# A change to a kernel

A Trainium2 kernel in Tile. Each change is traced through the code before it is run; then its result is given, and at the end why.

## The inputs

From the reference program:

~~~python
kernel_name = 'mk_gnn_preln_d1_gnn_r8_42dbf4'
_drawn_inputs = setup_inputs
def setup_inputs(seed: int=0):
    np.random.seed(seed)
    _w = jnp.asarray
    def _rec_inputs():
        import jax
        import jax.numpy as jnp
        _gk = jax.random.key(seed)
        x = -0.0003713 + 1 * jax.random.normal(jax.random.fold_in(_gk, 1), (12500, 128), jnp.float32)
        src = jax.random.randint(jax.random.fold_in(_gk, 2), (200000,), 0, 12500, jnp.int32)
        dst = jax.random.randint(jax.random.fold_in(_gk, 3), (200000,), 0, 12500, jnp.int32)
        _o = jnp.argsort(dst, stable=True)
        src = src[_o]
        dst = dst[_o]
        edge_weight = jax.random.uniform(jax.random.fold_in(_gk, 12), (200000,), jnp.float32, 0.0, 0.999999)
        return (x, src, dst, edge_weight)
    x, src, dst, edge_weight = _rec_inputs()
    def _L0_gnn_setup():
        import jax
        import jax.numpy as jnp
        import numpy as np
        N = 12500
        D = 128
        M = 200000
        TOPK = 16
        DECAY_LAMBDA = 1.0
        key = jax.random.key(seed)
        ks = jax.random.split(key, 7)
        scale = 1.0 / np.sqrt(D)
        return {'node_feats': jax.random.normal(ks[0], (N, D), jnp.float32), 'edge_index': jax.random.randint(ks[1], (2, M), 0, N, dtype=jnp.int64), 'edge_dt': jax.random.uniform(ks[2], (M,), jnp.float32), 'W_self': jax.random.normal(ks[3], (D, D), jnp.float32) * scale, 'W_msg': jax.random.normal(ks[4], (D, D), jnp.float32) * scale, 'W_Q': jax.random.normal(ks[5], (D, D), jnp.float32) * scale, 'W_K': jax.random.normal(ks[6], (D, D), jnp.float32) * scale}
    _L0_gnn_all = _L0_gnn_setup()
    _L0_gnn_in = {k: v for k, v in _L0_gnn_all.items() if k in ('W_self', 'W_msg', 'W_Q', 'W_K')}
    del _L0_gnn_all
    return {'x': x, 'src': src, 'dst': dst, 'edge_weight': edge_weight, 'L0_gnn_W_self': _L0_gnn_in['W_self'], 'L0_gnn_W_msg': _L0_gnn_in['W_msg'], 'L0_gnn_W_Q': _L0_gnn_in['W_Q'], 'L0_gnn_W_K': _L0_gnn_in['W_K']}
def setup_inputs(seed=0):
    import zlib
    import numpy as np
    out = dict(_drawn_inputs(seed))
    spreads = {}
    factors = {}
    for name, (base, spread) in spreads.items():
        noise = np.random.default_rng([zlib.crc32(name.encode()), seed]).standard_normal(out[name].shape)
        drawn = base * np.exp(spread * noise) if base else spread * noise
        out[name] = jnp.asarray(drawn.astype(out[name].dtype))
    for name, factor in factors.items():
        out[name] = (out[name] * factor).astype(out[name].dtype)
    return out
~~~

## The kernel

This version passes the check below. Parts that the changes do not touch are left out, as marked.

~~~python
import math
from contextlib import ExitStack
import concourse.bass as bass
import concourse.tile as tile
from concourse import mybir
from concourse.bass import ds
from concourse.masks import make_identity
from concourse._compat import with_exitstack
F32 = mybir.dt.float32
BF16 = mybir.dt.bfloat16
I32 = mybir.dt.int32
U32 = mybir.dt.uint32
AF = mybir.ActivationFunctionType
OP = mybir.AluOpType
AX = mybir.AxisListType
SP = mybir.EngineType.SP
PSUM = bass.MemoryType.PSUM
P = 128
TOPK = 16
EPS = 1e-5
NEG = -(2.0 ** 120)
FLOOR = -(2.0 ** 119)
GC = 14
NJ = GC + 1
KM = 40
WN = 40
HALO = 64
TAIL = 4
XT = 1024
RAW = 4
def largest_divisor(n, most):
    return max(d for d in range(1, most + 1) if n % d == 0)
PRE = 16
STEP = 8
WW = STEP * (NJ - 1) + WN
assert WW >= PRE + P
def lead(j):
    return STEP * j - PRE
def bc(ap, n):
    return ap.unsqueeze(2).to_broadcast([ap.shape[0], ap.shape[1], n])
def upper(ap):
    return ap.bitcast(BF16).rearrange("p (n two) -> p n two", two=2)[:, :, 1]
def bm(ap, n):
    return ap.unsqueeze(1).to_broadcast([ap.shape[0], n, ap.shape[1]])
# ... lines 45 to 57 left out
):
    nc = tc.nc
    N, D = x.shape
    (M,) = src.shape
    assert D == P and N >= XT and M < 1 << 24
    NT = -(-N // P)
    LAST = N - (NT - 1) * P
    CH = -(-M // P)
    G = -(-CH // GC)
    assert G > TAIL + 2
    EG = GC * P
    CPR = GC
    RW = CPR * P
    RR = -(-CH // CPR)
    RF = M // RW
    REM = M - RF * RW
    assert RR == G and RR <= P and RF > 1 and (REM == 0 or REM >= P)
    CW = GC * (G + 1)
    assert CW >= RR * CPR
    const = ctx.enter_context(tc.tile_pool(name="const", bufs=1))
    dram = ctx.enter_context(tc.tile_pool(name="dram", bufs=1, space=bass.MemoryType.DRAM))
    psum = ctx.enter_context(tc.tile_pool(name="psum", bufs=1, space=PSUM))
    h_tab = dram.tile([N + P, D], F32, name="h_tab")
    x_end = dram.tile([XT + P, D], F32, name="x_end")
    def bank(tag, bufs):
        return psum.tile([P, 512], F32, tag=tag, bufs=bufs, name=tag)
    ident = const.tile([P, P], F32, name="ident")
    ones = const.tile([P, 1], F32, name="ones")
    onerow = const.tile([1, P], F32, name="onerow")
    zrow = const.tile([1, WW], BF16, name="zrow")
    alz = [const.tile([P, NJ * (WW + STEP)], F32, name=f"alz{i}") for i in range(2)]
    sl1 = [const.tile([P, NJ, KM + 1], F32, name=f"sl1{i}") for i in range(2)]
    slots = const.tile([P, KM], F32, name="slots")
    nvec = const.tile([P, 1], F32, name="nvec")
    minus = const.tile([P, 1], F32, name="minus")
    rel = const.tile([RR, RW + P], BF16, name="rel")
    a_qk = const.tile([P, P], F32, name="a_qk")
    wselfT = const.tile([P, P], F32, name="wselfT")
    wmsgT = const.tile([P, P], F32, name="wmsgT")
    idx_all = const.tile([P, CW], I32, name="idx_all")
    dec_all = const.tile([P, CW], F32, name="dec_all")
    pd = const.tile([P, 32, G], BF16, name="pd")
    dlw = pd[:, 16:16 + NJ, :].rearrange("e j g -> e g j")
    minus_at = const.tile([32, 2, NJ, KM], BF16, name="minus_at")
    idxo = const.tile([P, TAIL], I32, name="idxo")
    row_i = const.tile([1, 2, G], I32, name="row_i")
    any_i = const.tile([1, 1], I32, name="any_i")
    uns = const.tile([1, 1], F32, name="uns")
    rows_pool = ctx.enter_context(tc.tile_pool(name="rows", bufs=1))
    chunks = [min(NJ, CH - GC * g) for g in range(G)]
    own = [min(GC, CH - GC * g) for g in range(G)]
    T = [{} for _ in range(G)]
    def gather(g, j0, j1, index, table=h_tab):
        if j0 == 0:
            T[g]["hs"] = rows_pool.tile([P, GC, D], F32, name="hs", bufs=8)
        for j in range(j0, j1):
            nc.gpsimd.indirect_dma_start(
                out=T[g]["hs"][:, j, :], out_offset=None, in_=table[0:N, :],
                in_offset=bass.IndirectOffsetOnAxis(ap=index(j), axis=0))
    PASSES = 6
    slowly = range(20, G - 2, PASSES)
    AT_A_TIME = -(-P // PASSES)
    AT_ONCE = 8
    def gather_at_once(g, table):
        gather(g, 0, own[g], lambda j: idx_all[:, GC * g + j:GC * g + j + 1], table)
    def let_go(g, k):
        j0, j1 = 2 * k, min(2 * k + 2, own[g] - (g in slowly))
        if j0 >= j1:
            return
        if k == 0:
            T[g]["ix"] = rows_pool.tile([P, GC], I32, name="ix", bufs=7)
        ix = T[g]["ix"]
        nc.vector.tensor_copy(ix[:, j0:j1], idx_all[:, GC * g + j0:GC * g + j1])
        gather(g, j0, j1, lambda j: ix[:, j:j + 1])
    def row_stats(pool, rows, n, name, between=lambda: None):
        st = pool.tile([rows.shape[0], n, 6], F32, bufs=1, name=f"st{name}")
        for t in range(n):
            if t == 3:
                between()
            nc.vector.bn_stats(st[:, t, :], rows[:, t, :])
        (m0, v0), (m1, v1) = ((st[:, :, k], st[:, :, k + 1]) for k in (1, 4))
        sm = pool.tile([rows.shape[0], n], F32, bufs=1, name=f"sm{name}")
        dm = pool.tile([rows.shape[0], n], F32, bufs=1, name=f"dm{name}")
        rs = pool.tile([rows.shape[0], n], F32, bufs=1, name=f"rs{name}")
        nc.vector.tensor_sub(dm, m0, m1)
        nc.vector.tensor_add(sm, m0, m1)
        nc.vector.scalar_tensor_tensor(dm, dm, D / 4.0, dm, op0=OP.mult, op1=OP.mult)
        nc.vector.tensor_add(rs, v0, v1)
        nc.vector.tensor_add(rs, rs, dm)
        nc.vector.tensor_scalar(rs, rs, 1.0 / D, EPS, op0=OP.mult, op1=OP.add)
        nc.scalar.sqrt(rs, rs)
        return rs, sm
    def normed(rows, n0, n1, rs, sm):
        if n0 == 0:
            nc.vector.reciprocal(rs, rs)
            nc.vector.scalar_tensor_tensor(sm, sm, -0.5, rs, op0=OP.mult, op1=OP.mult)
        for t in range(n0, n1):
            nc.scalar.activation(rows[:, t, :], rows[:, t, :], AF.Relu, bias=sm[:, t:t + 1],
                                 scale=rs[:, t:t + 1])
    def raw_stats(g):
        T[g]["raw"] = row_stats(rows_pool, T[g]["hs"], own[g], f"r{g % 2}")
    def raw_normed(g):
        normed(T[g]["hs"], 0, own[g], *T[g]["raw"])
    def raw_begun(g):
        normed(T[g]["hs"], 0, 1, *T[g]["raw"])
    def raw_finished(g, part):
        rows, (rs, sm) = T[g]["hs"], T[g]["raw"]
        if part < 3:
            normed(rows, 1 + 3 * part, 4 + 3 * part, rs, sm)
            return
        for t in range(10, own[g]):
            nc.vector.tensor_scalar(rows[:, t, :], rows[:, t, :], rs[:, t:t + 1], sm[:, t:t + 1],
                                    op0=OP.mult, op1=OP.add)
            nc.vector.tensor_scalar(rows[:, t, :], rows[:, t, :], 0.0, None, op0=OP.max)
    w0 = rows_pool.tile([P, NJ], F32, name="w0")
    zpad = rows_pool.tile([P, D], F32, name="zpad")
    later = []
    order = ctx.enter_context(ExitStack())
    order.enter_context(tc.manual_schedule())
    HP = largest_divisor(N, P)
    HT = N // HP
    sizes, left = [], HT
    for n in (5, 10, 20, 25, 25, 15):
        sizes.append(min(n, left))
        left -= sizes[-1]
    sizes = [n for n in sizes + [left] if n]
    cuts = [(a, b) for a, b in ((0, HP - HP % 16), (HP - HP % 16, HP)) if a < b]
    by_part = lambda a: a[0:N, :].rearrange("(p t) d -> p t d", t=HT)
    with tc.tile_pool(name="edges", bufs=1) as ep, ExitStack() as stage:
        prep = stage.enter_context(tc.tile_pool(name="prep", bufs=1))
        RL = HALO + RW
        src_r = ep.tile([RR, RL], I32, name="src_r")
        h0 = src_r.bitcast(F32)
        h1 = ep.tile([RR, RL], F32, name="h1")
        dst_r = ep.tile([RR, RL + P], I32, name="dst_r")
        ew_r = ep.tile([RR, RW], F32, name="ew_r")
        b_i = ep.tile([1, G], I32, name="b_i")
        bad = ep.tile([P, 4], F32, name="bad")
        row = ep.tile([1, 4, G + 1], F32, name="row")
        ws = [ep.tile([P, P], F32, name=f"w{k}_sb") for k in range(4)]
        def sixteens(a, b):
            m = b - (b - a) % 16
            return [(p, q) for p, q in ((a, m), (m, b)) if p < q]
        def load_rows(t, a):
            for p0, p1 in sixteens(0, RF):
                nc.sync.dma_start(t[p0:p1, 0:RW], a[p0 * RW:p1 * RW].rearrange("(p c) -> p c", c=RW))
            if REM:
                nc.sync.dma_start(t[RF:RF + 1, 0:REM], a[RF * RW:M].rearrange("(p c) -> p c", p=1))
                nc.sync.dma_start(t[RF:RF + 1, REM:RW], a[0:RW - REM].rearrange("(p c) -> p c", p=1))
        def to_columns(rows, lo, put):
            for j0 in range(0, CPR, 4):
                j1 = min(j0 + 4, CPR)
                pt = bank("q", 3)
                for j in range(j0, j1):
                    nc.tensor.transpose(pt[:, (j - j0) * RR:(j - j0 + 1) * RR],
                                        rows[:, lo + j * P:lo + (j + 1) * P], ident[0:RR, 0:RR])
                put(lambda t: t[:, j0:j1, :],
                    pt[:, 0:(j1 - j0) * RR].rearrange("e (j p) -> e j p", p=RR))
        load_rows(src_r, src)
        xs, t = [], 0
        for i, n in enumerate(sizes):
            xg = prep.tile([HP, n, D], F32, name=f"xg{i}")
            for a, b in cuts:
                nc.sync.dma_start(xg[a:b], by_part(x)[a:b, t:t + n, :])
            xs.append((t, n, xg))
            t += n
        for t, w in zip(ws, (w_q, w_k, w_self, w_msg)):
            nc.sync.dma_start(t, w)
        nc.sync.dma_start(b_i[:, 1:G], bass.AP(dst.tensor, dst.offset + EG - 1, [[EG, 1], [EG, G - 1]]))
        make_identity(nc, ident)
        nc.gpsimd.iota(slots, pattern=[[1, KM]], base=0, channel_multiplier=0,
                       allow_small_or_imprecise_dtypes=True)
        nc.gpsimd.iota(nvec, pattern=[[0, 1]], base=0, channel_multiplier=1,
                       allow_small_or_imprecise_dtypes=True)
        jj, eq = (alz[0][0:32, NJ * KM * k:NJ * KM * (k + 1)].rearrange("p (j k) -> p j k", k=KM) for k in range(2))
        nc.gpsimd.iota(jj, pattern=[[1, NJ], [0, KM]], base=0, channel_multiplier=0,
                       allow_small_or_imprecise_dtypes=True)
        nc.gpsimd.iota(dst_r, pattern=[[1, RL + P]], base=1 << 21, channel_multiplier=0)
        nc.gpsimd.memset(dst_r[0:1, 0:HALO], -1)
        nc.sync.dma_start(dst_r[0:1, HALO:], dst[0:RW + P].rearrange("(p c) -> p c", p=1))
        k = RF if REM else RF - 1
        for p0, p1 in sixteens(1, k):
            nc.sync.dma_start(dst_r[p0:p1, :],
                              bass.AP(dst.tensor, dst.offset + p0 * RW - HALO, [[RW, p1 - p0], [1, RL + P]]))
        nc.sync.dma_start(dst_r[k:k + 1, 0:HALO + M - k * RW], dst[k * RW - HALO:M].rearrange("(p c) -> p c", p=1))
        load_rows(ew_r, ew)
        nc.gpsimd.memset(alz[1], 0.0)
        nc.vector.memset(ones, 1.0)
        nc.vector.memset(onerow, 1.0)
        nc.vector.memset(zrow, 0.0)
# ... lines 248 to 252 left out
        for k in (15, 31):
            nc.vector.memset(pd[:, k, :], 1.0)
        nc.vector.memset(pd[:, GC:NJ, G - 1:G], 0.0)
        nc.vector.memset(dec_all[:, RR * CPR:CW], 0.0)
        nc.vector.tensor_scalar(minus, nvec, -1.0, None, op0=OP.mult)
        kk = ep.tile([32, 3], F32, name="kk")
        for w in range(2):
            nc.vector.tensor_scalar(kk[:, 0:1], nvec[0:32, :], -16.0 * w, None, op0=OP.add)
            nc.vector.tensor_scalar(kk[:, 1:2], kk[:, 0:1], 15.0, None, op0=OP.is_equal)
            nc.vector.tensor_scalar(eq, jj, kk[:, 0:1], None, op0=OP.is_equal)
            nc.vector.scalar_tensor_tensor(minus_at[:, w, :, :], bm(slots[0:32, :], NJ), kk[:, 1:2], eq,
                                           op0=OP.mult, op1=OP.subtract)
        src_f = src_r.bitcast(F32)[:, 0:RW]
        nc.vector.tensor_copy(src_f[:, 0:4 * P], src_r[:, 0:4 * P])
        nc.vector.tensor_copy(src_f[:, 4 * P:], src_r[:, 4 * P:RW])
        by_chunk = lambda t: t[:, 0:RR * CPR].rearrange("e (p j) -> e j p", j=CPR)
        to_columns(src_f, 0, lambda at, p: nc.vector.tensor_copy(at(by_chunk(idx_all)), p))
        for g in range(RAW):
            gather_at_once(g, x)
        stat = {0: row_stats(prep, xs[0][2], sizes[0], "x0")}
        def finish(i):
            t0, n, xg = xs[i]
            normed(xg, 0, n, *stat[i])
            for a, b in cuts:
                nc.sync.dma_start(by_part(h_tab)[a:b, t0:t0 + n, :], xg[a:b])
        for i in range(len(xs)):
            if i + 1 < len(xs):
                stat[i + 1] = row_stats(prep, xs[i + 1][2], sizes[i + 1], f"x{i + 1}", lambda: finish(i))
            else:
                finish(i)
        for j in range(NJ):
            nc.vector.memset(w0[:, j:j + 1], float(lead(j)))
        nc.vector.memset(alz[0], 0.0)
        for k in range(2):
            nc.vector.memset(sl1[k][:, :, KM:], 1.0)
        for g in range(2):
            raw_stats(g)
        pw = bank("s", 1)
        nc.tensor.matmul(pw[:, 0:P], lhsT=ws[0], rhs=ws[1], start=True, stop=True)
        nc.tensor.transpose(pw[:, P:2 * P], ws[2], ident)
        nc.tensor.transpose(pw[:, 2 * P:3 * P], ws[3], ident)
        nc.scalar.mul(a_qk, pw[:, 0:P], 1.0 / math.sqrt(D))
        nc.scalar.copy(wselfT, pw[:, P:2 * P])
        nc.scalar.copy(wmsgT, pw[:, 2 * P:3 * P])
        first, used, count = row[:, 0, 0:G], row[:, 1, 0:G], row[:, 2, 0:G]
        nc.vector.tensor_scalar(row[:, 0, 1:G], b_i[:, 1:G], 1.0, None, op0=OP.add)
        nc.vector.tensor_copy(used, first)
        nc.vector.tensor_sub(count, row[:, 0, 1:G + 1], first)
        nc.vector.tensor_scalar(row[:, 1, 0:G - TAIL], row[:, 0, 0:G - TAIL], float(N - P), None, op0=OP.min)
        nc.vector.tensor_copy(row_i[:, 0, :], used)
        nc.vector.tensor_scalar(row[:, 3, 0:TAIL], row[:, 0, G - TAIL:G], float(-(N - XT)), 0.0,
                                op0=OP.add, op1=OP.max)
        nc.vector.tensor_copy(row_i[:, 1, G - TAIL:G], row[:, 3, 0:TAIL])
        let_go(RAW, 0)
        pb = bank("s", 1)
        nc.tensor.matmul(pb[:, 0:G], lhsT=onerow, rhs=used, start=True, stop=True)
        nc.tensor.matmul(pb[:, G:2 * G], lhsT=onerow, rhs=count, start=True, stop=True)
        dst_f = dst_r.bitcast(F32)
        nc.vector.tensor_copy(dst_f, dst_r)
        let_go(RAW, 1)
        nc.vector.tensor_scalar(rel, dst_f[:, HALO:], dst_f[:, HALO - 1:HALO], 1.0, op0=OP.subtract, op1=OP.subtract)
        let_go(RAW, 2)
        raw_normed(0)
        nc.vector.memset(h0[:, 0:1], 0.0)
        nc.vector.tensor_tensor(h0[:, 1:RL], dst_f[:, 1:RL], dst_f[:, 0:RL - 1], op=OP.is_equal)
        let_go(RAW, 3)
        nc.vector.tensor_tensor_scan(h1, h0, h0, 0.0, op0=OP.mult, op1=OP.add)
        let_go(RAW, 4)
        raw_normed(1)
        bb = rows_pool.tile([P, 2, G], F32, name="bb")
        nc.vector.tensor_copy(bb, pb[:, 0:2 * G].rearrange("p (a g) -> p a g", a=2))
        for j0 in range(0, NJ, 4):
            j1 = min(j0 + 4, NJ)
            pt = bank("q", 3)
            for j in range(j0, j1):
                nc.tensor.matmul(pt[:, (j - j0) * RR:(j - j0 + 1) * RR], lhsT=rel[:, j * P:(j + 1) * P],
                                 rhs=upper(ident[0:RR, 0:RR]), start=True, stop=True)
            nc.vector.tensor_tensor(pd[:, 16 + j0:16 + j1, :],
                                    pt[:, 0:(j1 - j0) * RR].rearrange("e (j g) -> e j g", g=RR),
                                    bc(w0[:, j0:j1], RR), op=OP.subtract)
        to_columns(h1, HALO, lambda at, p: nc.scalar.copy(at(pd), p))
        nc.scalar.copy(pd[:, GC:NJ, 0:G - 1], pd[:, 0:1, 1:G])
        to_columns(ew_r, 0, lambda at, p: nc.scalar.activation(at(by_chunk(dec_all)), p, AF.Exp, scale=-1.0))
        let_go(RAW, 5)
        nc.vector.scalar_tensor_tensor(h0[:, HALO:RL], dst_f[:, HALO - 1:RL - 1], 0.0, dst_f[:, HALO:RL],
                                       op0=OP.add, op1=OP.is_gt, accum_out=bad[0:RR, 1:2])
        flags = ep.tile([1, 4], F32, name="flags")
        nc.vector.tensor_reduce(flags[:, 0:1], count, axis=AX.X, op=OP.max)
        nc.vector.tensor_scalar(flags[:, 0:1], flags[:, 0:1], float(P), None, op0=OP.is_gt)
        nc.vector.tensor_scalar(flags[:, 1:2], row[:, 0, G - TAIL:G - TAIL + 1], float(N - XT), None, op0=OP.is_lt)
        nc.vector.tensor_scalar(flags[:, 2:3], row[:, 0, G - TAIL - 1:G - TAIL], float(N - P), None, op0=OP.is_gt)
        nc.vector.tensor_reduce(bad[0:1, 3:4], flags[:, 0:3], axis=AX.X, op=OP.add)
        ends = rel.rearrange("g (j p) -> g j p", p=P)
        lo, hi = ends[:, :, 0], ends[:, :, P - 1]
        at_most = ep.tile([RR, 2], F32, name="at_most")
        below, out_of = (ep.tile([RR, NJ], F32, name=f"out_of{k}") for k in range(2))
        nc.vector.tensor_scalar(at_most[:, 0:1], dst_f[:, HALO - 1:HALO], -1.0, float(N - 2), op0=OP.mult, op1=OP.add)
        nc.vector.tensor_copy(at_most[:, 1:2], rel[:, EG - 1:EG])
        nc.vector.tensor_tensor(at_most[:, 0:1], at_most[:, 0:1], at_most[:, 1:2], op=OP.min)
        nc.vector.tensor_scalar(out_of, hi, at_most[:, 0:1], None, op0=OP.min)
        nc.vector.tensor_tensor(out_of, out_of, w0[0:RR, :], op=OP.subtract)
        nc.vector.tensor_scalar(out_of, out_of, WN - 0.5, None, op0=OP.is_gt)
        nc.vector.tensor_scalar(below, lo, 0.0, None, op0=OP.max)
        nc.vector.tensor_tensor(below, below, w0[0:RR, :], op=OP.subtract)
        nc.vector.scalar_tensor_tensor(out_of, below, 0.0, out_of, op0=OP.is_lt, op1=OP.max)
        nc.vector.tensor_scalar(below, lo, at_most[:, 0:1], None, op0=OP.is_le)
        nc.vector.scalar_tensor_tensor(out_of, out_of, 1.0, below, op0=OP.mult, op1=OP.mult,
                                       accum_out=bad[0:RR, 2:3])
        badc = rows_pool.tile([P, 4], F32, name="badc")
        nc.vector.tensor_copy(badc, bad)
        let_go(RAW, 6)
        t0 = ep.tile([P, TAIL], F32, name="t0")
        t1 = ep.tile([P, TAIL], F32, name="t1")
        nc.vector.tensor_scalar(t0, bb[:, 1, G - TAIL:G], nvec, float(1 << 20), op0=OP.is_le, op1=OP.mult)
        nc.vector.tensor_scalar(t1, bb[:, 0, G - TAIL:G], nvec, None, op0=OP.add)
        nc.vector.tensor_add(t1, t1, t0)
        nc.vector.tensor_copy(idxo, t1)
    def all_checked():
        pb = bank("x", 1)
        nc.tensor.matmul(pb[0:1, 0:4], lhsT=ones, rhs=badc, start=True, stop=True)
        total = rows_pool.tile([1, 1], F32, name="total")
        nc.vector.tensor_reduce(total, pb[0:1, 0:4], axis=AX.X, op=OP.add)
        nc.vector.tensor_scalar(any_i, total, 1.0, None, op0=OP.min)
        nc.vector.tensor_scalar(uns, pb[0:1, 1:2], 1.0, None, op0=OP.min)
# ... lines 377 to 381 left out
    def to_out(pool, po, hT_cols, agg, rden, x_t):
        agn = pool.tile([P, D], F32, name="agn")
        nc.scalar.activation(agn, agg, AF.Copy, scale=rden)
        nc.tensor.transpose(po[:, 0:P], agn, ident)
        aggT = pool.tile([P, P], F32, name="aggT")
        nc.scalar.copy(aggT, po[:, 0:P])
        nc.tensor.matmul(po[:, P:2 * P], lhsT=hT_cols, rhs=wselfT, start=True, stop=False)
        nc.tensor.matmul(po[:, P:2 * P], lhsT=aggT, rhs=wmsgT, start=False, stop=True)
        o = pool.tile([P, D], F32, name="o")
        nc.vector.scalar_tensor_tensor(o, po[:, P:2 * P], 0.0, x_t, op0=OP.max, op1=OP.add)
        return o
    def softmax_rest(pool, v16):
        top = pool.tile([P, 1], F32, name="top")
        nc.vector.tensor_scalar(top, v16[:, 0:1], FLOOR, None, op0=OP.max)
        nm = pool.tile([P, 1], F32, name="nm")
        nc.vector.tensor_scalar(nm, top, -1.0, None, op0=OP.mult)
        e16 = pool.tile([P, TOPK], F32, name="e16")
        den = pool.tile([P, 1], F32, name="den")
        nc.scalar.activation(e16, v16, AF.Exp, bias=nm, accum_out=den)
        rden = pool.tile([P, 1], F32, name="rden")
        nc.vector.tensor_scalar(rden, den, 0.25, None, op0=OP.max)
        nc.vector.reciprocal(rden, rden)
        return top, e16, rden
    with tc.tile_pool(name="win", bufs=2) as win:
        so = bank("s", 1)
        et = bank("e", 1)
        def rows_of(g, j):
            if j == GC - 1 and g in slowly:
                return T[g]["late"]
            return T[g]["hs"][:, j, :] if j < GC else T[g + 1]["hs"][:, 0, :]
        def start_of(g, row, most):
            return nc.values_load(row_i[0:1, row, g:g + 1], engines=[SP], min_val=0, max_val=most,
                                  skip_runtime_bounds_check_because="clamped above")
        def load_nodes(g):
            k = G - TAIL
            st = start_of(g, 0, N - P if g < k else N)
            T[g]["h_r"] = rows_pool.tile([P, D], F32, name="h_r", bufs=3)
            nc.sync.dma_start(T[g]["h_r"], h_tab[ds(st, P), :])
            T[g]["x_t"] = rows_pool.tile([P, D], F32, name="x_t", bufs=10)
            if g < k:
                nc.sync.dma_start(T[g]["x_t"], x[ds(st, P), :])
            else:
                nc.sync.dma_start(T[g]["x_t"], x_end[ds(start_of(g, 1, XT), P), :])
        def h_turned(g):
            nc.tensor.transpose(so[:, 0:P], T[g]["h_r"], ident)
        def h_turned_out(g):
            T[g]["hT"] = win.tile([P, P], F32, name="hT", bufs=8)
            nc.scalar.copy(T[g]["hT"], so[:, 0:P])
        def q_made(g):
            nc.tensor.matmul(so[:, P:2 * P], lhsT=T[g]["hT"], rhs=a_qk, start=True, stop=True)
        def q_out(g):
            T[g]["q"] = win.tile([P, D], F32, name="q", bufs=2)
            nc.scalar.copy(T[g]["q"], so[:, P:2 * P])
        def far_of(g, b):
            n0, n1 = 4 * P * b, min(4 * P * (b + 1), chunks[g] * P)
            if n0 >= n1:
                return
            if b == 0:
                T[g]["far"] = win.tile([P, NJ * P], BF16, name="far")
            pr = bank("a", 1)
            nc.tensor.matmul(pr[:, 0:n1 - n0], lhsT=upper(ident[0:RR, g:g + 1]).to_broadcast([RR, P]),
                             rhs=rel[:, n0:n1], start=True, stop=True)
            nc.scalar.activation(T[g]["far"][:, n0:n1], pr[:, 0:n1 - n0], AF.Square, bias=minus)
        def to_edges(g):
            n = chunks[g] * P
            T[g]["to_e"] = win.tile([P, NJ * P], F32, name="to_e", bufs=4)
            nc.scalar.activation(T[g]["to_e"][:, 0:n], T[g]["far"][:, 0:n], AF.Relu, bias=1.0, scale=-1.0)
        def edges_turned(g):
            pr = bank("a", 1)
            nc.tensor.matmul(pr[0:32, 0:P], lhsT=pd[:, :, g], rhs=upper(ident),
                             start=True, stop=True)
            T[g]["pdT"] = win.tile([32, P], BF16, name="pdT")
            nc.scalar.copy(T[g]["pdT"], pr[0:32, 0:P])
        def away(g, b):
            if b == 0:
                T[g]["aw"] = win.tile([P, 2 * NJ * KM], BF16, name="aw")
            n0, n1 = 400 * b, 400 * b + 400
            pr = bank("a", 1)
            nc.tensor.matmul(pr[:, 0:400], lhsT=T[g]["pdT"],
                             rhs=minus_at.rearrange("k w j s -> k (w j s)")[:, n0:n1], start=True, stop=True)
            nc.scalar.activation(T[g]["aw"][:, n0:n1], pr[:, 0:400], AF.Square)
        def places(g):
            T[g]["opo"] = win.tile([P, 2, NJ, KM], F32, name="opo", bufs=4)
            nc.scalar.activation(T[g]["opo"].rearrange("e w j s -> e (w j s)"), T[g]["aw"], AF.Relu, bias=1.0,
                                 scale=-1.0)
            T[g]["po"], T[g]["ow"] = T[g]["opo"][:, 0], T[g]["opo"][:, 1]
        def q_to_edges(g, b):
            j0, j1 = 4 * b, min(4 * b + 4, chunks[g])
            if j0 >= j1:
                return
            T[g]["pq", b] = pq = bank("q", 3)
            for j in range(j0, j1):
                nc.tensor.matmul(pq[:, (j - j0) * P:(j - j0 + 1) * P],
                                 lhsT=T[g]["to_e"][:, j * P:(j + 1) * P], rhs=T[g]["q"], start=True, stop=True)
        def scores(g, b):
            if b == 0:
                T[g]["s"] = win.tile([P, NJ], F32, name="s", bufs=4)
            for j in range(4 * b, min(4 * b + 4, chunks[g])):
                c = GC * g + j
                prod = win.tile([P, D], F32, name="prod")
                nc.vector.scalar_tensor_tensor(
                    prod, rows_of(g, j), dec_all[:, c:c + 1],
                    T[g]["pq", b][:, (j % 4) * P:(j % 4 + 1) * P],
                    op0=OP.mult, op1=OP.mult, accum_out=T[g]["s"][:, j:j + 1])
        def scores_in_slots(g):
            n = chunks[g]
            nc.vector.tensor_tensor(sl1[g % 2][:, 0:n, 0:KM], T[g]["po"][:, 0:n, :],
                                    bc(T[g]["s"][:, 0:n], KM), op=OP.mult)
        def slots_by_node(g, b):
            n = chunks[g]
            if b == 0:
                nc.tensor.matmul(et[0:KM + 1, 0:WW], lhsT=zrow[:, 0:KM + 1], rhs=zrow, start=True, stop=False)
            for j in range(5 * b, min(5 * b + 5, n)):
                nc.tensor.matmul(et[0:KM + 1, STEP * j:STEP * j + WN], lhsT=sl1[g % 2][:, j, :],
                                 rhs=T[g]["ow"][:, j, :], start=False, stop=(j == n - 1))
        def slots_out(g):
            T[g]["eT"] = win.tile([KM + 1, P], F32, name="eT")
            nc.scalar.copy(T[g]["eT"], et[0:KM + 1, PRE:PRE + P])
        def node_by_slots(g):
            nc.tensor.transpose(et[:, 256:256 + KM + 1], T[g]["eT"], ident[0:KM + 1, 0:KM + 1])
        def best(g):
            pt = et[:, 256:256 + KM + 1]
            ell = win.tile([P, KM], F32, name="ell")
            nc.vector.tensor_scalar(ell, slots, pt[:, KM:KM + 1], NEG, op0=OP.is_ge, op1=OP.mult)
            nc.vector.tensor_add(ell, ell, pt[:, 0:KM])
            T[g]["v16"] = v16 = win.tile([P, TOPK], F32, name="v16")
            rest = win.tile([P, KM], F32, name="rest")
# ... lines 509 to 512 left out
            T[g]["km"] = km = win.tile([P, KM + 3], F32, name="km")
# ... lines 514 to 517 left out
        def sum_of_exps(g):
            T[g]["e16"] = win.tile([P, TOPK], F32, name="e16")
            T[g]["den"] = win.tile([P, 1], F32, name="den")
            nc.scalar.activation(T[g]["e16"], T[g]["v16"], AF.Exp, bias=T[g]["km"][:, KM:KM + 1],
                                 accum_out=T[g]["den"])
        def one_over_sum(g):
            T[g]["rden"] = rden = win.tile([P, 1], F32, name="rden", bufs=4)
            nc.vector.tensor_scalar(rden, T[g]["den"], 0.25, None, op0=OP.max)
            nc.vector.reciprocal(rden, rden)
        def kept_to_edges(g):
            T[g]["px"] = px = psum.tile([P, NJ + 1, 64], F32, tag="x", bufs=1, name="x")
            for j in range(chunks[g]):
                nc.tensor.matmul(px[:, j, 0:KM + 3], lhsT=upper(T[g]["to_e"][:, j * P:(j + 1) * P]),
                                 rhs=upper(T[g]["km"]), start=True, stop=True)
        def on_edges(g):
            n, px = chunks[g], T[g]["px"]
            T[g]["up"] = up = win.tile([P, NJ], F32, name="up", bufs=3)
            nc.vector.tensor_reduce(up[:, 0:n], px[:, 0:n, KM:KM + 3], axis=AX.X, op=OP.add)
            nc.vector.tensor_add(up[:, 0:n], up[:, 0:n], T[g]["s"][:, 0:n])
            nc.vector.tensor_scalar(up[:, 0:n], up[:, 0:n], 0.0, None, op0=OP.min)
            mine = win.tile([P, NJ, KM], F32, name="mine", bufs=1)
            nc.vector.tensor_tensor(mine[:, 0:n, :], px[:, 0:n, 0:KM], T[g]["po"][:, 0:n, :], op=OP.mult)
            T[g]["kept"] = kept = win.tile([P, NJ], F32, name="kept", bufs=3)
            nc.vector.tensor_reduce(kept[:, 0:n], mine[:, 0:n, :], axis=AX.X, op=OP.add)
        def exps(g):
            n = chunks[g]
            nc.scalar.activation(T[g]["up"][:, 0:n], T[g]["up"][:, 0:n], AF.Exp)
        def weights(g):
            n, kept = chunks[g], T[g]["kept"]
            nc.vector.tensor_tensor(kept[:, 0:n], T[g]["up"][:, 0:n], kept[:, 0:n], op=OP.mult)
            nc.vector.tensor_tensor(alz[g % 2].rearrange("e (j w) -> e j w", w=WW + STEP)[:, 0:n, 0:WN],
                                    T[g]["ow"][:, 0:n, :], bc(kept[:, 0:n], WN), op=OP.mult)
        def sums(g, part, at=None):
            n = chunks[g]
            if part == 0:
                T[g]["pa"] = et[:, 384:384 + P] if at is None else at
            half = n // 2
            for j in range(half) if part == 0 else range(half, n):
                nc.tensor.matmul(T[g]["pa"], lhsT=alz[g % 2][:, WW * j + PRE:WW * j + PRE + P],
                                 rhs=rows_of(g, j), start=(j == 0), stop=(j == n - 1))
        def sums_out(g):
            T[g]["agn"] = win.tile([P, D], F32, name="agn")
            nc.scalar.activation(T[g]["agn"], T[g]["pa"], AF.Copy, scale=T[g]["rden"])
        def sums_turned(g):
            nc.tensor.transpose(so[:, 2 * P:3 * P], T[g]["agn"], ident)
        def sums_turned_out(g):
            T[g]["aggT"] = win.tile([P, P], F32, name="aggT")
            nc.scalar.copy(T[g]["aggT"], so[:, 2 * P:3 * P])
        def products(g):
            nc.tensor.matmul(so[:, 3 * P:4 * P], lhsT=T[g]["hT"], rhs=wselfT, start=True, stop=False)
            nc.tensor.matmul(so[:, 3 * P:4 * P], lhsT=T[g]["aggT"], rhs=wmsgT, start=False, stop=True)
        def output(g):
            T[g]["o"] = win.tile([P, D], F32, name="o")
            nc.vector.scalar_tensor_tensor(T[g]["o"], so[:, 3 * P:4 * P], 0.0, T[g]["x_t"],
                                           op0=OP.max, op1=OP.add)
        def store(g):
            if g < G - TAIL:
                nc.sync.dma_start(out[ds(start_of(g, 0, N - P), P), :], T[g]["o"])
            else:
                k = g - (G - TAIL)
                nc.gpsimd.indirect_dma_start(
                    out=out[:, :], out_offset=bass.IndirectOffsetOnAxis(ap=idxo[:, k:k + 1], axis=0),
                    in_=T[g]["o"], in_offset=None, bounds_check=N - 1, oob_is_err=False)
        def some_rows(g, part):
            c = GC * g + GC - 1
            if part == 0:
                T[g]["late"] = win.tile([P, D], F32, name="late")
                T[g]["late_i"] = win.tile([1, P], I32, name="late_i")
                nc.sync.dma_start(T[g]["late_i"], src[c * P:(c + 1) * P].rearrange("(o p) -> o p", o=1))
            last = min(AT_A_TIME * (part + 1), P)
            for e in range(AT_A_TIME * part, last, AT_ONCE):
                f = min(e + AT_ONCE, last)
                _, numbers = nc.values_load_multi_w_load_instructions(
                    T[g]["late_i"][0:1, e:f], engines=[SP], min_val=0, max_val=N - 1,
                    skip_runtime_bounds_check_because="nodes' numbers")
                for k, st in enumerate(numbers):
                    nc.sync.dma_start(T[g]["late"][e + k:e + k + 1, :], h_tab[ds(st, 1), :])
        def at(g, stage, *args):
            if 0 <= g < G:
                stage(g, *args)
        for i in range(-3, G - 1):
            at(i + 3, load_nodes)
# ... lines 600 to 602 left out
            if i == 8:
                nc.sync.dma_start(h_tab[N:N + P, :], zpad)
                nc.sync.dma_start(x_end[XT:XT + P, :], zpad)
                nc.sync.dma_start(x_end[0:XT, :], x[N - XT:N, :])
            def raw(part):
                if i in (1, 2):
                    raw_finished(i + 1, part)
            def more(k):
                if i in (-1, 0, 1):
                    g = i + 6
                else:
                    g, k = (i + 4, k + 2) if k < 5 else (i + 5, k - 5)
                    if g < 8:
                        return
                if i >= -1 and g < G:
                    let_go(g, k)
# ... lines 619 to 628 left out
            at(i + 1, far_of, 1)
            raw(0)
            for b in range(3):
                at(i - 1, slots_by_node, b)
# ... lines 633 to 637 left out
            at(i - 1, slots_out)
            raw(1)
            at(i, q_to_edges, 2)
            at(i + 1, far_of, 3)
            raw(2)
            at(i + 2, h_turned)
            at(i, scores, 0)
# ... lines 645 to 665 left out
            at(i + 1, places)
            at(i, scores, 3)
            at(i, scores_in_slots)
            if i == 0:
                raw_stats(2)
                raw_stats(3)
                raw_begun(2)
                raw_begun(3)
            if i in (1, 2):
                raw_finished(i + 1, 3)
            more(6)
            at(i + 2, q_made)
            if i > 0 and later:
                later.pop(0)()
        L = G - 1
        blocks = -(-chunks[L] // 4)
        def turned(g):
            sums_turned(g)
            sums_turned_out(g)
        def begun(g):
            sums(g, 0, bank("a", 1)[:, 0:P])
        def all_slots(g):
            for b in range(3):
                slots_by_node(g, b)
            slots_out(g)
        def kept_on_edges(g):
            one_over_sum(g)
            on_edges(g)
            exps(g)
        def written(g):
            output(g)
            store(g)
# ... lines 698 to 755 left out
    GR = 4
    GP = largest_divisor(M // GR, P)
    GE = GR * GP
    NCHUNK = M // GE
    NB = NT + 1
    assert NCHUNK * GE == M and NB <= P
    with tc.tile_pool(name="gen", bufs=1) as gen, tc.If(nc.values_load(
            any_i[0:1, 0:1], min_val=0, max_val=1,
            skip_runtime_bounds_check_because="0 or 1") > 0):
        iot = gen.tile([P, TOPK + GE], F32, name="iot")
        nc.gpsimd.iota(iot, pattern=[[1, TOPK + GE]], base=0, channel_multiplier=0,
                       allow_small_or_imprecise_dtypes=True)
        cand = gen.tile([P, TOPK + GE], F32, name="cand")
        csrc = gen.tile([P, TOPK + GE], F32, name="csrc")
        v16 = gen.tile([P, TOPK], F32, name="v16g")
        gT = gen.tile([P, P], F32, name="gTg")
        hTt = gen.tile([P, P], F32, name="hTt")
        nid_t = gen.tile([P, 1], F32, name="nid_t")
        rows_i = gen.tile([1, 3, NT], I32, name="rows_i")
        nid_g = gen.tile([P, NT], F32, name="nid_g")
# ... lines 776 to 781 left out
        pos = gen.tile([NB, 1], F32, name="pos")
        nc.vector.memset(pos, 0.0)
        bound = gen.tile([NB, 1], F32, name="bound")
# ... lines 785 to 787 left out
        while step:
            probe = gen.tile([NB, 1], I32, name="probe")
            nc.vector.tensor_scalar(probe, pos, float(step - 1), float(M - 1), op0=OP.add, op1=OP.min)
            seen = gen.tile([NB, 1], I32, name="seen")
# ... lines 792 to 794 left out
            less = gen.tile([NB, 1], F32, name="less")
            nc.vector.tensor_scalar(less, seen, bound, None, op0=OP.is_lt)
            inside = gen.tile([NB, 1], F32, name="inside")
# ... lines 798 to 802 left out
        row = gen.tile([1, 4, NT + 1], F32, name="grow")
        lo, hi, clo, chi = row[:, 0, 0:NT], row[:, 0, 1:NB], row[:, 1, 0:NT], row[:, 2, 0:NT]
# ... lines 805 to 815 left out
        def chunk(k):
            k = nc.s_assert_within(k, 0, NCHUNK - 1,
                                   skip_runtime_bounds_check_because="the loop ends at NCHUNK or before")
            e_i = gen.tile([GR, GP], I32, name="ge_i")
            nc.sync.dma_start(e_i, src[ds(k * GE, GE)].rearrange("(c p) -> c p", p=GP))
            e_w = gen.tile([GR, GP], F32, name="ge_w")
            nc.sync.dma_start(e_w, ew[ds(k * GE, GE)].rearrange("(c p) -> c p", p=GP))
            dstb = gen.tile([P, GE], I32, name="gdstb")
            nc.sync.dma_start(dstb, dst[ds(k * GE, GE)].partition_broadcast(P))
            srcb = gen.tile([P, GE], I32, name="gsrcb")
            nc.sync.dma_start(srcb, src[ds(k * GE, GE)].partition_broadcast(P))
            e_f = gen.tile([GR, GP], F32, name="ge_f")
# ... lines 828 to 831 left out
            idx = gen.tile([GP, GR], I32, name="gidx")
            nc.vector.tensor_copy(idx, pe[0:GP, 0:GR])
            dec = gen.tile([GP, GR], F32, name="gdec")
            nc.scalar.activation(dec, pe[0:GP, 64:64 + GR], AF.Exp, scale=-1.0)
            hs = gen.tile([GP, GR, D], F32, name="ghs")
# ... lines 837 to 843 left out
            hdT = gen.tile([P, GE], F32, name="ghdT")
# ... lines 845 to 847 left out
            mask = gen.tile([P, GE], BF16, name="gmask")
# ... lines 849 to 851 left out
            at = gen.tile([P, TOPK], U32, name="gat")
            rest = gen.tile([P, TOPK + GE], F32, name="grest")
# ... lines 854 to 858 left out
            at_f = gen.tile([P, TOPK], F32, name="gat_f")
            nc.vector.tensor_copy(at_f, at)
            new = gen.tile([P, TOPK], F32, name="gnew")
# ... lines 862 to 866 left out
        def known(field, T, most, engines=None):
            more = {} if engines is None else {"engines": engines}
            return nc.values_load(rows_i[0:1, field, ds(T, 1)], min_val=0, max_val=most,
                                  skip_runtime_bounds_check_because="clamped above", **more)
        with tc.For_i(0, NT, 1) as T:
            n0 = known(0, T, N - P)
            nc.vector.tensor_copy(nid_t, nid_g[:, ds(T, 1)])
            h_r = gen.tile([P, D], F32, name="gh_r")
            nc.sync.dma_start(h_r, h_tab[ds(n0, P), :])
            x_t = gen.tile([P, D], F32, name="gx_t")
# ... lines 877 to 888 left out
            idx = gen.tile([P, TOPK], I32, name="gidx16")
            nc.vector.tensor_copy(idx, csrc[:, 0:TOPK])
            agg = gen.tile([P, D], F32, name="gagg")
            nc.vector.memset(agg, 0.0)
            for j in range(TOPK):
                hj = gen.tile([P, D], F32, name="ghj", bufs=4)
# ... lines 895 to 900 left out
_INS = ["x", "src", "dst", "edge_weight", "L0_gnn_W_self", "L0_gnn_W_msg", "L0_gnn_W_Q", "L0_gnn_W_K"]
def kernel(**inputs):
# ... lines 903 to 909 left out
    for name in _INS:
        a = _np.ascontiguousarray(inputs[name])
        arrays[f"in_{name}_dram"] = a
        args.append(nc.dram_tensor(f"in_{name}_dram", a.shape, _mybir.dt.from_np(a.dtype), kind="ExternalInput").ap())
    shape = arrays["in_x_dram"].shape
    args.append(nc.dram_tensor("out_0_dram", shape, F32, kind="ExternalOutput").ap())
# ... lines 916 to 920 left out
~~~

## The check

Each version is built for the chip and then run in the instruction-level simulator with its race detector on. The run must end, and the outputs must be finite and agree with the reference within bounds. A version can fail by a data race, a semaphore race, a deadlock, NaN or inf, wrong values, a read of memory that it has not written, or a refusal by the build. The simulator fills memory that was never written with NaN and refuses most reads of bytes that still belong to an earlier tile. Tile gives a tile its slot at its first write; tiles of one tag take their slots in the order in which the code first writes them, while other ready work may be reordered; a deadlock over slots is found when the kernel is built.

## Change 1, to the kernel above

~~~diff
--- before.py
+++ after.py
@@ -108,7 +108,7 @@
     own = [min(GC, CH - GC * g) for g in range(G)]
     T = [{} for _ in range(G)]
     def gather(g, j0, j1, index, table=h_tab):
-        if j0 == 0:
+        if "hs" not in T[g]:
             T[g]["hs"] = rows_pool.tile([P, GC, D], F32, name="hs", bufs=8)
         for j in range(j0, j1):
             nc.gpsimd.indirect_dma_start(
@@ -157,18 +157,20 @@
     def raw_stats(g):
         T[g]["raw"] = row_stats(rows_pool, T[g]["hs"], own[g], f"r{g % 2}")
     def raw_normed(g):
-        normed(T[g]["hs"], 0, own[g], *T[g]["raw"])
+        normed(T[g]["hs"], 0, 9, *T[g]["raw"])
+    def raw_on_dve(g, n0):
+        rows, (rs, sm) = T[g]["hs"], T[g]["raw"]
+        for t in range(n0, own[g]):
+            nc.vector.tensor_scalar(rows[:, t, :], rows[:, t, :], rs[:, t:t + 1], sm[:, t:t + 1],
+                                    op0=OP.mult, op1=OP.add)
+            nc.vector.tensor_scalar(rows[:, t, :], rows[:, t, :], 0.0, None, op0=OP.max)
     def raw_begun(g):
         normed(T[g]["hs"], 0, 1, *T[g]["raw"])
     def raw_finished(g, part):
-        rows, (rs, sm) = T[g]["hs"], T[g]["raw"]
         if part < 3:
-            normed(rows, 1 + 3 * part, 4 + 3 * part, rs, sm)
-            return
-        for t in range(10, own[g]):
-            nc.vector.tensor_scalar(rows[:, t, :], rows[:, t, :], rs[:, t:t + 1], sm[:, t:t + 1],
-                                    op0=OP.mult, op1=OP.add)
-            nc.vector.tensor_scalar(rows[:, t, :], rows[:, t, :], 0.0, None, op0=OP.max)
+            normed(T[g]["hs"], 1 + 3 * part, 4 + 3 * part, *T[g]["raw"])
+        else:
+            raw_on_dve(g, 10)
     w0 = rows_pool.tile([P, NJ], F32, name="w0")
     zpad = rows_pool.tile([P, D], F32, name="zpad")
     later = []
@@ -183,8 +185,7 @@
     sizes = [n for n in sizes + [left] if n]
     cuts = [(a, b) for a, b in ((0, HP - HP % 16), (HP - HP % 16, HP)) if a < b]
     by_part = lambda a: a[0:N, :].rearrange("(p t) d -> p t d", t=HT)
-    with tc.tile_pool(name="edges", bufs=1) as ep, ExitStack() as stage:
-        prep = stage.enter_context(tc.tile_pool(name="prep", bufs=1))
+    with tc.tile_pool(name="prep", bufs=1) as prep, tc.tile_pool(name="edges", bufs=1) as ep:
         RL = HALO + RW
         src_r = ep.tile([RR, RL], I32, name="src_r")
         h0 = src_r.bitcast(F32)
@@ -204,15 +205,18 @@
             if REM:
                 nc.sync.dma_start(t[RF:RF + 1, 0:REM], a[RF * RW:M].rearrange("(p c) -> p c", p=1))
                 nc.sync.dma_start(t[RF:RF + 1, REM:RW], a[0:RW - REM].rearrange("(p c) -> p c", p=1))
-        def to_columns(rows, lo, put):
+        def to_columns(rows, lo, put, banks=(("q", 3),)):
             for j0 in range(0, CPR, 4):
                 j1 = min(j0 + 4, CPR)
-                pt = bank("q", 3)
+                pt = bank(*banks[j0 // 4 % len(banks)])
                 for j in range(j0, j1):
                     nc.tensor.transpose(pt[:, (j - j0) * RR:(j - j0 + 1) * RR],
                                         rows[:, lo + j * P:lo + (j + 1) * P], ident[0:RR, 0:RR])
                 put(lambda t: t[:, j0:j1, :],
                     pt[:, 0:(j1 - j0) * RR].rearrange("e (j p) -> e j p", p=RR))
+        EARLY = 4
+        idx_0 = ep.tile([P, EARLY], I32, name="idx_0")
+        nc.sync.dma_start(idx_0, src[0:EARLY * P].rearrange("(j p) -> p j", p=P))
         load_rows(src_r, src)
         xs, t = [], 0
         for i, n in enumerate(sizes):
@@ -241,7 +245,7 @@
                               bass.AP(dst.tensor, dst.offset + p0 * RW - HALO, [[RW, p1 - p0], [1, RL + P]]))
         nc.sync.dma_start(dst_r[k:k + 1, 0:HALO + M - k * RW], dst[k * RW - HALO:M].rearrange("(p c) -> p c", p=1))
         load_rows(ew_r, ew)
-        nc.gpsimd.memset(alz[1], 0.0)
+        gather(0, 0, EARLY, lambda j: idx_0[:, j:j + 1], x)
         nc.vector.memset(ones, 1.0)
         nc.vector.memset(onerow, 1.0)
         nc.vector.memset(zrow, 0.0)
@@ -267,7 +271,8 @@
         nc.vector.tensor_copy(src_f[:, 4 * P:], src_r[:, 4 * P:RW])
         by_chunk = lambda t: t[:, 0:RR * CPR].rearrange("e (p j) -> e j p", j=CPR)
         to_columns(src_f, 0, lambda at, p: nc.vector.tensor_copy(at(by_chunk(idx_all)), p))
-        for g in range(RAW):
+        gather(0, EARLY, own[0], lambda j: idx_all[:, j:j + 1], x)
+        for g in range(1, RAW):
             gather_at_once(g, x)
         stat = {0: row_stats(prep, xs[0][2], sizes[0], "x0")}
         def finish(i):
@@ -276,6 +281,8 @@
             for a, b in cuts:
                 nc.sync.dma_start(by_part(h_tab)[a:b, t0:t0 + n, :], xg[a:b])
         for i in range(len(xs)):
+            if i + 2 == len(xs):
+                nc.vector.memset(alz[1], 0.0)
             if i + 1 < len(xs):
                 stat[i + 1] = row_stats(prep, xs[i + 1][2], sizes[i + 1], f"x{i + 1}", lambda: finish(i))
             else:
@@ -313,12 +320,20 @@
         nc.vector.tensor_scalar(rel, dst_f[:, HALO:], dst_f[:, HALO - 1:HALO], 1.0, op0=OP.subtract, op1=OP.subtract)
         let_go(RAW, 2)
         raw_normed(0)
+        others = (("a", 1), ("e", 1), ("x", 1))
+        to_columns(ew_r, 0, lambda at, p: nc.scalar.activation(at(by_chunk(dec_all)), p, AF.Exp, scale=-1.0),
+                   others)
         nc.vector.memset(h0[:, 0:1], 0.0)
-        nc.vector.tensor_tensor(h0[:, 1:RL], dst_f[:, 1:RL], dst_f[:, 0:RL - 1], op=OP.is_equal)
+        quarters = [(a, min(a + RL // 4, RL)) for a in range(0, RL, RL // 4)]
+        for a, b in quarters:
+            nc.vector.tensor_tensor(h0[:, max(a, 1):b], dst_f[:, max(a, 1):b], dst_f[:, max(a, 1) - 1:b - 1],
+                                    op=OP.is_equal)
         let_go(RAW, 3)
-        nc.vector.tensor_tensor_scan(h1, h0, h0, 0.0, op0=OP.mult, op1=OP.add)
+        for a, b in quarters:
+            nc.vector.tensor_tensor_scan(h1[:, a:b], h0[:, a:b], h0[:, a:b],
+                                         0.0 if a == 0 else h1[:, a - 1:a], op0=OP.mult, op1=OP.add)
         let_go(RAW, 4)
-        raw_normed(1)
+        raw_begun(1)
         bb = rows_pool.tile([P, 2, G], F32, name="bb")
         nc.vector.tensor_copy(bb, pb[:, 0:2 * G].rearrange("p (a g) -> p a g", a=2))
         for j0 in range(0, NJ, 4):
@@ -330,9 +345,9 @@
             nc.vector.tensor_tensor(pd[:, 16 + j0:16 + j1, :],
                                     pt[:, 0:(j1 - j0) * RR].rearrange("e (j g) -> e j g", g=RR),
                                     bc(w0[:, j0:j1], RR), op=OP.subtract)
-        to_columns(h1, HALO, lambda at, p: nc.scalar.copy(at(pd), p))
+        raw_on_dve(0, 9)
+        to_columns(h1, HALO, lambda at, p: nc.scalar.copy(at(pd), p), others)
         nc.scalar.copy(pd[:, GC:NJ, 0:G - 1], pd[:, 0:1, 1:G])
-        to_columns(ew_r, 0, lambda at, p: nc.scalar.activation(at(by_chunk(dec_all)), p, AF.Exp, scale=-1.0))
         let_go(RAW, 5)
         nc.vector.scalar_tensor_tensor(h0[:, HALO:RL], dst_f[:, HALO - 1:RL - 1], 0.0, dst_f[:, HALO:RL],
                                        op0=OP.add, op1=OP.is_gt, accum_out=bad[0:RR, 1:2])
@@ -438,7 +453,7 @@
                 return
             if b == 0:
                 T[g]["far"] = win.tile([P, NJ * P], BF16, name="far")
-            pr = bank("a", 1)
+            pr = bank("q", 3) if g == 0 else bank("a", 1)
             nc.tensor.matmul(pr[:, 0:n1 - n0], lhsT=upper(ident[0:RR, g:g + 1]).to_broadcast([RR, P]),
                              rhs=rel[:, n0:n1], start=True, stop=True)
             nc.scalar.activation(T[g]["far"][:, n0:n1], pr[:, 0:n1 - n0], AF.Square, bias=minus)
@@ -456,7 +471,7 @@
             if b == 0:
                 T[g]["aw"] = win.tile([P, 2 * NJ * KM], BF16, name="aw")
             n0, n1 = 400 * b, 400 * b + 400
-            pr = bank("a", 1)
+            pr = bank("q", 3) if g == 0 else bank("a", 1)
             nc.tensor.matmul(pr[:, 0:400], lhsT=T[g]["pdT"],
                              rhs=minus_at.rearrange("k w j s -> k (w j s)")[:, n0:n1], start=True, stop=True)
             nc.scalar.activation(T[g]["aw"][:, n0:n1], pr[:, 0:400], AF.Square)
@@ -605,7 +620,7 @@
                 nc.sync.dma_start(x_end[XT:XT + P, :], zpad)
                 nc.sync.dma_start(x_end[0:XT, :], x[N - XT:N, :])
             def raw(part):
-                if i in (1, 2):
+                if i in (0, 1, 2):
                     raw_finished(i + 1, part)
             def more(k):
                 if i in (-1, 0, 1):
@@ -666,13 +681,13 @@
             at(i + 1, places)
             at(i, scores, 3)
             at(i, scores_in_slots)
+            if i in (0, 1, 2):
+                raw_finished(i + 1, 3)
             if i == 0:
                 raw_stats(2)
                 raw_stats(3)
                 raw_begun(2)
                 raw_begun(3)
-            if i in (1, 2):
-                raw_finished(i + 1, 3)
             more(6)
             at(i + 2, q_made)
             if i > 0 and later:
~~~

### Trace

1. The hunks in order.
 - `gather`: the tile `hs` is made when absent from `T[g]` instead of when `j0 == 0`.
 - `raw_normed` covers rows 0 to 8; new `raw_on_dve(g, n0)`; `raw_finished` calls it for part 3.
 - Pools: `prep` is opened outside `edges`; `stage` disappears.
 - `to_columns` gains `banks`; new tile `idx_0` [128, 4] int32 with one DMA from `src`.
 - The GpSimd memset of `alz[1]` goes; `gather(0, 0, EARLY, ...)` takes its place.
 - The rest of group 0 is gathered through `idx_all`; groups 1 to 3 as before.
 - `alz[1]` is zeroed on VectorE when `i + 2 == len(xs)`.
 - `ew_r` columns move earlier, on PSUM tags `a`, `e`, `x`; the compare and the scan run in quarters; `raw_begun(1)` replaces `raw_normed(1)`.
 - `raw_on_dve(0, 9)` is added; the `h1` columns use the other tags.
 - `far_of` and `away` take tag `q` for group 0.
 - `raw` runs also at i = 0; part 3 moves ahead of `raw_stats(2)`.

2. Sizes. CH = 1563, G = RR = 112, RW = 1792, RF = 111, REM = 1088, RL = 1856, own[0] = 14, chunks[0] = 15. HP = 125, HT = 100, so `sizes` is 5, 10, 20, 25, 25, 15 and `len(xs)` is 6.

3. Does `idx_0` hold the same node numbers as `idx_all`? `src[0:512].rearrange("(j p) -> p j", p=P)` puts src[128j + p] at [p, j]. In `idx_all`, column CPR·row + j at partition p is row 0's element j·128 + p, the same. The source has 4-byte runs, which is slow but legal; `b_i` is loaded with a strided last dim too, and 512 short runs are far below the Trainium skill's (DMA: Bandwidth & Descriptors) 65,535 per engine. The DMA is first on the sync queue and waits for nothing.

4. Group 0's tile. The first call, with j 0 to 3, finds no "hs" and makes it; the second, j 4 to 13, writes the same tile. `raw_stats(0)` reads all 14 rows, each written by one of the two calls. For group 4, `let_go` with k = 0 makes it, and later k find it. First writes still go 0, 1, 2, ... over eight slots.

5. Could the earlier gather touch bytes in use? `hs` lies in `rows_pool`, open throughout, and the table is `x`, an input. The gather needs only the `idx_0` DMA, which Tile orders.

6. `alz[1]`. Its memset now falls at i = 4 of the `xs` loop; its first writer otherwise is `weights(1)` and first reader `sums(1)`, both in the window loop. `jj` and `eq` live in `alz[0]`, still zeroed after their use. Nothing reads the removed memset's bytes in between.

7. Normalisation of group 0. `normed(hs, 0, 9)` takes the reciprocal and forms `sm`, then ACT does rows 0 to 8. `raw_on_dve(0, 9)` does rows 9 to 13 as rows·rs + sm, then max 0: the same affine and Relu. It comes before `scores(0, ...)`. All 14 rows are treated once.

8. Normalisation of group 1. `raw_begun(1)` does row 0, which group 0's fifteenth chunk reads as `T[g + 1]["hs"][:, 0, :]`. At i = 0 parts 0, 1, 2 do rows 1 to 3, 4 to 6, 7 to 9, and part 3 does 10 to 13. `scores(1, 0)` comes at i = 1. No row is missed or done twice.

9. Do the statistics survive? `rsr1`, `smr1` and `str1` have one slot each, and `raw_stats(3)` takes them at i = 0. Had part 3 stayed after that, group 1's `rs` would have been a replaced tile. The moved lines `if i in (0, 1, 2): raw_finished(i + 1, 3)` stand before `raw_stats(2)` and `raw_stats(3)`, so group 1's last read precedes the next write in code order. At i = 1 and i = 2 groups 2 and 3 finish as before.

10. The compare in quarters: RL // 4 = 464, ranges (0,464), (464,928), (928,1392), (1392,1856). First trip writes h0[1:464] from dst_f[1:464] and dst_f[0:463]; second writes 464:928 against 463:927; last ends at 1856 against 1855. Column 0 is zeroed by the memset. `h0` overlays `src_r`, whose last readers, the transposes into `idx_all`, come earlier.

11. The scan in quarters. State is h0·state + h0. The second trip starts from `h1[:, 463:464]`, the last output of the first, a [112, 1] fp32 operand starting at partition 0 like the other inputs. The read column is outside the written range. The Trainium skill's VectorE text warns that a [P,1] result used by the next op is stale without a wait; Tile tracks the RAW on `h1` and supplies it. The inputs share quadrant 0, so the two-quadrant hang condition is not met.

12. PSUM capacity. `s` 1, `q` 3, `a` 1, `e` 1, and `x` is [128, 16, 64] fp32 = 4 KiB, two banks: 8 in all. The early [128, 512] tiles of `x` use half of a slot sized for the largest tile of the tag, as `all_checked` also does. No tag's count grows.

13. `to_columns` with `others`: j0 = 0, 4, 8, 12 takes `a`, `e`, `x`, `a`. Widest write is 4·112 = 448 columns, inside one bank. The second `a` waits for the ACT read of the first, which precedes it in code. `et` is first written by `slots_by_node(0)`, after both uses of `e`, and no new `e` tile is written after that by a changed line. Can stale written-bits hurt `et`? Its opening matmul has `start=True`, which clears the bits over its quadrants, and `sums` also opens with start. That closes.

14. Could `q` deadlock for group 0? `far_of(0, b)` makes four tiles, `away(0, b)` three, each read by one ACT instruction directly after its matmul. They belong to i = -1, or an earlier trip; some call lines are left out. `q_to_edges(0, 2)` is printed at i = 0, so at most two `pq` tiles of group 0 could be live before then, leaving a third slot. From group 1 on `a` is used again.

15. `ew_r` moved earlier. It is loaded long before; `dec_all`'s tail memset touches other columns. ACT's Exp there comes before the window's first `scores`. PE, ACT and VectorE each keep code order, and every wait points to earlier code, so no cycle arises.

16. Pools. Nesting is still last opened, first closed, and both close before `win`. `edges` gains one small tile; the rest is unchanged, so the sum is skipped. No printed line uses `stage`.

17. Weighing. The riskiest new access is group 1's late read of `rs` and `sm` in shared one-slot tags, closed by the move of part 3 ahead of `raw_stats(3)`. Next is `q` for group 0, closed by immediate ACT reads. No printed line leads to a failure; the forecast is a pass, with some doubt over left-out call sites.

Verdict before the run: it passes the check (chance of passing: 88 in 100).

### Result

The version passed the check. It also gave the right result on a Trainium2 chip.

## Why change 1 passed

A near version deadlocked:

~~~text
DeadlockException: Deadlock detected!
Tile h_r_1639 (needed by I-1640, InstDMACopy from kernel.py::434) is waiting for a slot of tag 'h_r' (without tag= or offset=, a tile's tag is its name) of pool 'rows' (bufs=3); all of that tag's slots are held by h_r_1060, h_r_1279, h_r_1462.
Tile a_1308 (needed by I-1309, InstMatmult from kernel.py::457) is waiting for a slot of tag 'a' (without tag= or offset=, a tile's tag is its name) of pool 'psum' (bufs=1); all of that tag's slots are held by a_1298.
[cut]
~~~

From that version to this one:

~~~diff
--- before.py
+++ after.py
@@ -682,4 +682,6 @@
             at(i, scores, 3)
             at(i, scores_in_slots)
+            if i in (0, 1, 2):
+                raw_finished(i + 1, 3)
             if i == 0:
                 raw_stats(2)
@@ -687,6 +689,4 @@
                 raw_begun(2)
                 raw_begun(3)
-            if i in (0, 1, 2):
-                raw_finished(i + 1, 3)
             more(6)
             at(i + 2, q_made)
~~~

The easiest place to break was group 1's statistics. `row_stats` makes `st`, `sm`, `dm` and `rs` with `bufs=1` and names that end in `f"r{g % 2}"`, so groups 1 and 3 share one slot per name. The change defers most of group 1's normalising into trip i = 0, where `raw_finished(1, 3)` reads group 1's `rs` and `sm`. Here that call stands before `raw_stats(3)`, so the last reader of the old tiles is already in the queues when the new tiles are first written.

In the near version the two blocks are swapped, and that is the only difference. `raw_stats(3)` needs the slots of `rs` and `sm`, which are freed only after `raw_finished(1, 3)` has read them for group 1's rows 10 to 13, yet those reads come later on VectorE under `tc.manual_schedule()`. VectorE's order therefore waits on itself. The build reported "Deadlock detected!". The printed part of the message names waits on `h_r` and `a`, not `rsr1` or `smr1`; these are likely downstream of the stalled VectorE, and the cut part may name the pair.

In the kernel before the change, group 1 was finished by `raw_normed(1)` before the window loop, so the late block served only groups 2 and 3. The deciding rule comes from the code, `bufs=1` with a shared name, and Tile's slot rule.

The trace in hindsight. The forecast was right. Step 9 decided it: it names the one-slot tags and the moved lines, though it calls the alternative "a replaced tile" where the near run shows a deadlock at build. Step 13 holds: with j0 = 0, 4, 8, 12 each of the two `to_columns` calls takes `e` once, and both calls stand before the window loop; that `et` is first written by `slots_by_node(0)` rests on left-out call lines in part. Step 14 also leans on unprinted call sites, those of `away` and some of `far_of`; the pass settles that `q` does not deadlock. Step 15's "every wait points to earlier code" was a general claim, borne out by the build.

To carry over. When work on a tile is deferred past its old place, find the tile of the same tag that next takes its slot and check that, in code order under a manual schedule, the deferred last read still precedes that tile's first write.
